# Consolidating the modulation-weight loads and semaphores, and replacing shared closure state in the PE slot scheduler of an adaLN attention and LoRA block

A Trainium2 kernel in raw Bass, reviewed for correctness before it was run.

## The reference

~~~python
import numpy as np
import jax
import jax.numpy as jnp
def _softmax(x, axis=-1):
    return jax.nn.softmax(x, axis=axis)
def _gelu(x):
    return jax.nn.gelu(x, approximate=True)
def _silu(x):
    return jax.nn.silu(x)
def _sigmoid(x):
    return jax.nn.sigmoid(x)
def _layernorm(x, axis=-1, eps=1e-05):
    m = jnp.mean(x, axis=axis, keepdims=True)
    v = jnp.var(x, axis=axis, keepdims=True)
    return (x - m) / jnp.sqrt(v + eps)
def _scatter_add(tgt, idx, src, axis=0):
    return tgt.at[idx].add(src)
def _segment_sum(src, seg, n):
    return jax.ops.segment_sum(src, seg, n)
kernel_name = 'mk_adaln_d1_jaxref_r8_b2a806'
def setup_inputs(seed: int=0):
    np.random.seed(seed)
    _w = jnp.asarray
    def _L0_attn_setup():
        import jax, jax.numpy as jnp
        import numpy as np
        H = 32
        G = 8
        D = 128
        HID = 512
        THETA = 10000.0
        def _rope(x, pos):
            half = D // 2
            inv_freq = 1.0 / THETA ** (jnp.arange(0, half, dtype=jnp.float32) / half)
            ang = pos[:, None].astype(jnp.float32) * inv_freq[None, :]
            cos = jnp.cos(ang)[None, None]
            sin = jnp.sin(ang)[None, None]
            x1, x2 = (x[..., :half], x[..., half:])
            return jnp.concatenate([x1 * cos - x2 * sin, x1 * sin + x2 * cos], axis=-1)
        key = jax.random.key(seed)
        ks = jax.random.split(key, 9)
        s = 0.02
        return {'hidden_states': jax.random.normal(ks[0], (1, 256, HID), jnp.float32), 'Wq': jax.random.normal(ks[1], (HID, H * D), jnp.float32) * s, 'bq': jnp.zeros((H * D,), jnp.float32), 'Wk': jax.random.normal(ks[2], (HID, G * D), jnp.float32) * s, 'bk': jnp.zeros((G * D,), jnp.float32), 'Wv': jax.random.normal(ks[3], (HID, G * D), jnp.float32) * s, 'bv': jnp.zeros((G * D,), jnp.float32), 'Wo': jax.random.normal(ks[4], (H * D, HID), jnp.float32) * s, 'bo': jnp.zeros((HID,), jnp.float32)}
    _L0_attn_in = _L0_attn_setup()
    def _L0_ffn_setup():
        import jax, jax.numpy as jnp
        import numpy as np
        B, S, D_IN, D_OUT = (2, 256, 512, 512)
        E, K, R = (8, 2, 16)
        SCALING = 32.0 / 16.0
        key = jax.random.key(seed)
        ks = jax.random.split(key, 6)
        x = jax.random.normal(ks[0], (B, S, D_IN), dtype=jnp.float32)
        gate_w = jax.random.normal(ks[1], (E, D_IN), dtype=jnp.float32) * 0.02
        base_w = jax.random.normal(ks[2], (D_OUT, D_IN), dtype=jnp.float32) * 0.02
        base_b = jax.random.normal(ks[3], (D_OUT,), dtype=jnp.float32) * 0.02
        lora_A = jax.random.normal(ks[4], (E, R, D_IN), dtype=jnp.float32) * 0.02
        lora_B = jax.random.normal(ks[5], (E, D_OUT, R), dtype=jnp.float32) * 0.02
        return {'x': x, 'gate_w': gate_w, 'base_w': base_w, 'base_b': base_b, 'lora_A': lora_A, 'lora_B': lora_B}
    _L0_ffn_in = _L0_ffn_setup()
    _L0_c = _w((lambda *s: np.random.randn(*s).astype(np.float32) * 0.05)(2, 512))
    _L0_wmod = _w((lambda *s: np.random.randn(*s).astype(np.float32) * 0.05)(512, 6 * 512) * 512 ** (-0.5))
    _d = {'L0_attn_hidden_states': _L0_attn_in['hidden_states'], 'L0_attn_Wq': _L0_attn_in['Wq'], 'L0_attn_bq': _L0_attn_in['bq'], 'L0_attn_Wk': _L0_attn_in['Wk'], 'L0_attn_bk': _L0_attn_in['bk'], 'L0_attn_Wv': _L0_attn_in['Wv'], 'L0_attn_bv': _L0_attn_in['bv'], 'L0_attn_Wo': _L0_attn_in['Wo'], 'L0_attn_bo': _L0_attn_in['bo'], 'L0_ffn_gate_w': _L0_ffn_in['gate_w'], 'L0_ffn_base_w': _L0_ffn_in['base_w'], 'L0_ffn_base_b': _L0_ffn_in['base_b'], 'L0_ffn_lora_A': _L0_ffn_in['lora_A'], 'L0_ffn_lora_B': _L0_ffn_in['lora_B'], 'L0_c': _L0_c, 'L0_wmod': _L0_wmod}
    _x0 = _d['L0_attn_hidden_states']
    _d['L0_attn_hidden_states'] = jax.random.normal(jax.random.fold_in(jax.random.key(seed), 1), (2, 512, 512), dtype=_x0.dtype)
    del _x0
    return _d
def reference(L0_attn_hidden_states, L0_attn_Wq, L0_attn_bq, L0_attn_Wk, L0_attn_bk, L0_attn_Wv, L0_attn_bv, L0_attn_Wo, L0_attn_bo, L0_ffn_gate_w, L0_ffn_base_w, L0_ffn_base_b, L0_ffn_lora_A, L0_ffn_lora_B, L0_c, L0_wmod):
    def _L0_attn_ref(hidden_states, Wq, bq, Wk, bk, Wv, bv, Wo, bo):
        import jax, jax.numpy as jnp
        import numpy as np
        H = 32
        G = 8
        D = 128
        HID = 512
        THETA = 10000.0
        def _rope(x, pos):
            half = D // 2
            inv_freq = 1.0 / THETA ** (jnp.arange(0, half, dtype=jnp.float32) / half)
            ang = pos[:, None].astype(jnp.float32) * inv_freq[None, :]
            cos = jnp.cos(ang)[None, None]
            sin = jnp.sin(ang)[None, None]
            x1, x2 = (x[..., :half], x[..., half:])
            return jnp.concatenate([x1 * cos - x2 * sin, x1 * sin + x2 * cos], axis=-1)
        B, S, _ = hidden_states.shape
        R = H // G
        q = hidden_states @ Wq + bq
        k = hidden_states @ Wk + bk
        v = hidden_states @ Wv + bv
        q = q.reshape(B, S, H, D).transpose(0, 2, 1, 3)
        k = k.reshape(B, S, G, D).transpose(0, 2, 1, 3)
        v = v.reshape(B, S, G, D).transpose(0, 2, 1, 3)
        pos = jnp.arange(S)
        q = _rope(q, pos)
        k = _rope(k, pos)
        qg = q.reshape(B, G, R, S, D)
        scores = jnp.einsum('bgrsd,bgtd->bgrst', qg, k) / jnp.sqrt(jnp.float32(D))
        causal = jnp.tril(jnp.ones((S, S), dtype=bool))
        scores = jnp.where(causal[None, None, None], scores, jnp.finfo(scores.dtype).min)
        probs = jax.nn.softmax(scores, axis=-1)
        ctx = jnp.einsum('bgrst,bgtd->bgrsd', probs, v)
        ctx = ctx.reshape(B, H, S, D).transpose(0, 2, 1, 3).reshape(B, S, H * D)
        return ctx @ Wo + bo
    def _L0_ffn_ref(x, gate_w, base_w, base_b, lora_A, lora_B):
        import jax, jax.numpy as jnp
        import numpy as np
        B, S, D_IN, D_OUT = (2, 256, 512, 512)
        E, K, R = (8, 2, 16)
        SCALING = 32.0 / 16.0
        gate_logits = jnp.einsum('bsd,ed->bse', x, gate_w)
        weights, selected = jax.lax.top_k(gate_logits, K)
        weights = jax.nn.softmax(weights.astype(jnp.float32), axis=2).astype(x.dtype)
        result = jnp.einsum('bsd,od->bso', x, base_w) + base_b
        w_full = jnp.sum(jax.nn.one_hot(selected, E, dtype=x.dtype) * weights[..., None], axis=2)
        low = jnp.einsum('bsd,erd->ebsr', x, lora_A)
        lora_out = jnp.einsum('ebsr,eor,bse->bso', low, lora_B, w_full)
        result = result + SCALING * lora_out
        return result
    x = L0_attn_hidden_states
    mod = (_silu(L0_c) @ L0_wmod).reshape(L0_c.shape[0], 6, 1, -1)
    sa, ca, ga, sb, cb, gb = (mod[:, 0], mod[:, 1], mod[:, 2], mod[:, 3], mod[:, 4], mod[:, 5])
    ga = (2 * (ga >= 0) - 1) * jnp.maximum(jnp.abs(ga), 0.25)
    gb = (2 * (gb >= 0) - 1) * jnp.maximum(jnp.abs(gb), 0.25)
    h = _layernorm(x, axis=-1) * (1 + ca) + sa
    x = x + ga * _L0_attn_ref(h, L0_attn_Wq, L0_attn_bq, L0_attn_Wk, L0_attn_bk, L0_attn_Wv, L0_attn_bv, L0_attn_Wo, L0_attn_bo)
    h = _layernorm(x, axis=-1) * (1 + cb) + sb
    x = x + gb * _L0_ffn_ref(h, L0_ffn_gate_w, L0_ffn_base_w, L0_ffn_base_b, L0_ffn_lora_A, L0_ffn_lora_B)
    return x
_drawn_inputs = setup_inputs
def setup_inputs(seed=0):
    import zlib
    import numpy as np
    out = dict(_drawn_inputs(seed))
    spreads = {'L0_attn_bq': (0.0, 0.8),
     'L0_attn_bk': (0.0, 0.8),
     'L0_attn_bv': (0.0, 0.1),
     'L0_attn_bo': (0.0, 0.329)}
    factors = {'L0_attn_Wq': 8.0,
     'L0_attn_Wk': 8.0,
     'L0_attn_Wv': 3.457,
     'L0_ffn_gate_w': 5.123,
     'L0_ffn_base_b': 8.0,
     'L0_ffn_lora_A': 4.364,
     'L0_ffn_lora_B': 4.351}
    for name, (base, spread) in spreads.items():
        noise = np.random.default_rng([zlib.crc32(name.encode()), seed]).standard_normal(out[name].shape)
        drawn = base * np.exp(spread * noise) if base else spread * noise
        out[name] = jnp.asarray(drawn.astype(out[name].dtype))
    for name, factor in factors.items():
        out[name] = (out[name] * factor).astype(out[name].dtype)
    return out
~~~

## The kernel before

This version passed the check below.

Parts that the change does not touch are left out, as marked.

~~~python
from contextlib import ExitStack
import concourse.bass as bass
from concourse import mybir
B, S, HID = 2, 512, 512
H, G, D = 32, 8, 128
R = H // G
P = 128
KT = HID // P
NT = S // P
E, RANK = 8, 16
EPS = 1e-5
SCALE = float(D) ** -0.5
MASKED = -(2.0 ** 127)
SLOTS = B * NT
TRI = [0, 1, 3, 6, 10]
ITEMS = 2 + R
ROPES = 1 + R
K_, V_ = 0, 2
QS = [1, 3, 4, 5]
LORA_PAD = 256
NM = B * NT
V2 = [2, 3, 4, 5]
SPLIT_AT = {(0, 0): [0, 1], (0, 3): [2], (1, 0): [3, 4, 5]}
FILLS = [(2, 0, 2), (2, 0, 2), (2, 1, 2, 3), (3, 0, 1, 1, 3)]
WO_ORDER = [0, 3, 1, 2]
WO_POOL = 1
CTX_HALVES = [slice(0, 2 * P), slice(2 * P, 4 * P)]
F32 = mybir.dt.float32
F32R = mybir.dt.float32r
U32 = mybir.dt.uint32
ALU = mybir.AluOpType
ACT = mybir.ActivationFunctionType
def adaln_block(nc, x, Wq, Wk, Wv, Wo, bq, bk, bv, bo, gateT, baseT, base_b, loraAT, loraB, c, wmod,
                consts, iota8, out):
    ctx = ExitStack()
    with ctx:
        def sb(name, shape, dt=F32, stack=ctx):
            return stack.enter_context(nc.sbuf_tensor(name, shape, dt))
        def sem(name):
            return ctx.enter_context(nc.semaphore(name))
        const = sb("const", [P, 3 * S + P])
        cos = const[:, 0:S]
        sin = const[:, S:2 * S]
        mask = const[:, 2 * S:3 * S]
        ident = const[:, 3 * S:3 * S + P]
        acc = sb("acc", [P, B * NT, HID])
        cT = sb("cT", [P, B, KT])
        siluT = sb("siluT", [P, KT, B])
        modT = sb("modT", [P, 6, KT, B])
        stats = sb("stats", [P, B * NT, 6])
        mv = sb("mv", [P, B * NT, 2])
        var = sb("var", [P, B * NT])
        rstd = sb("rstd", [P, B * NT])
        half = sb("half", [P, B * NT])
        bq_sb = sb("bq_sb", [P, H])
        bk_sb = sb("bk_sb", [P, G])
        bv_sb = sb("bv_sb", [P, G])
        negmax = sb("negmax", [P, 2, R])
        rowsum = sb("rowsum", [P, 2, R])
        rinv = sb("rinv", [P, 2, R])
        gw = sb("gw", [P, KT, E])
        io8 = sb("io8", [P, E])
        top = sb("top", [P, 8])
# ... lines 64 to 67 left out
        size = sb("size", [P, 2, KT * B])
        PS = [ctx.enter_context(nc.psum_tensor(f"bank{k}", [P, 512], F32)) for k in range(8)]
        s_bank = [PS[0], PS[1], PS[2], PS[0]]
        pt_bank = [PS[3], PS[4]]
        ctx_bank = PS[5]
        A_, B_ = PS[6], PS[7]
        s_x = [sem(f"s_x{b}") for b in range(B)]
        s_ident = sem("s_ident")
        s_const, s_c, s_bias, s_bo = sem("s_const"), sem("s_c"), sem("s_bias"), sem("s_bo")
        s_wm = [sem(f"s_wm{k}") for k in range(2)]
        s_rawk, s_rawv, s_rawq, s_rawo = sem("s_rawk"), sem("s_rawv"), sem("s_rawq"), sem("s_rawo")
        s_expc, s_silu = sem("s_expc"), sem("s_silu")
        s_modp, s_mod = sem("s_modp"), sem("s_mod")
        s_half, s_var, s_rstd = sem("s_half"), sem("s_var"), sem("s_rstd")
        s_dve = sem("s_dve")
        s_xn, s_xnT, s_ht, s_hhi, s_hlo = sem("s_xn"), sem("s_xnT"), sem("s_ht"), sem("s_hhi"), sem("s_hlo")
        s_whi, s_wlo, s_wohi, s_wolo = sem("s_whi"), sem("s_wlo"), sem("s_wohi"), sem("s_wolo")
        s_wolo_pool = sem("s_wolo_pool")
        s_proj, s_rope, s_rot, s_qkhi, s_qklo = sem("s_proj"), sem("s_rope"), sem("s_rot"), sem("s_qkhi"), sem("s_qklo")
        s_vt, s_vtr, s_vhi, s_vlo = sem("s_vt"), sem("s_vtr"), sem("s_vhi"), sem("s_vlo")
        s_scores, s_negmax, s_exp, s_rinv, s_prob = sem("s_scores"), sem("s_negmax"), sem("s_exp"), sem("s_rinv"), sem("s_prob")
        s_pt, s_pthi, s_ptlo = sem("s_pt"), sem("s_pthi"), sem("s_ptlo")
        s_ctx, s_ctxhi, s_ctxlo, s_o, s_acc = sem("s_ctx"), sem("s_ctxhi"), sem("s_ctxlo"), sem("s_o"), sem("s_acc")
        t_x = [sem(f"t_x{m}") for m in range(NM)]
        t_wm = [sem(f"t_wm{v}") for v in V2]
        t_base, t_la, t_lb, t_gw, t_bb = sem("t_base"), sem("t_la"), sem("t_lb"), sem("t_gw"), sem("t_bb")
        t_modcopy, t_mod, t_ncol, t_bc, t_bcd = sem("t_modcopy"), sem("t_mod"), sem("t_ncol"), sem("t_bc"), sem("t_bcd")
        t_lahi, t_lalo, t_lbhi, t_lblo = sem("t_lahi"), sem("t_lalo"), sem("t_lbhi"), sem("t_lblo")
        t_basehi, t_baselo, t_gbb = sem("t_basehi"), sem("t_baselo"), sem("t_gbb")
        t_pool = sem("t_pool")
        t_gated, t_var, t_rstd, t_xn, t_xT = sem("t_gated"), sem("t_var"), sem("t_rstd"), sem("t_xn"), sem("t_xT")
        t_h, t_hhi, t_hlo, t_gate, t_low = sem("t_h"), sem("t_hhi"), sem("t_hlo"), sem("t_gate"), sem("t_low")
        t_diff, t_e, t_lw, t_lwT, t_lwhi, t_lwlo = (sem("t_diff"), sem("t_e"), sem("t_lw"), sem("t_lwT"),
                                                    sem("t_lwhi"), sem("t_lwlo"))
        t_y, t_prod, t_out, t_outlast, t_done = sem("t_y"), sem("t_prod"), sem("t_out"), sem("t_outlast"), sem("t_done")
        with ExitStack() as attn:
            hThi = sb("hThi", [P, KT, B * S], F32R, attn)
            hTlo = sb("hTlo", [P, KT, B * S], F32R, attn)
            wqkv = {hl: sb(f"wqkv{hl}", [P, ITEMS, KT, P], F32R, attn) for hl in ("hi", "lo")}
            wo = {hl: sb(f"wo{hl}", [P, R, HID], F32R, attn) for hl in ("hi", "lo")}
            rawk = sb("rawk", [P, KT, P], F32, attn)
            rawv = sb("rawv", [P, KT, P], F32, attn)
            rawq = sb("rawq", [P, KT, R * P], F32, attn)
            rawo = sb("rawo", [P, R, HID], F32, attn)
            qkhi = sb("qkhi", [P, 2, ROPES, S], F32R, attn)
            qklo = sb("qklo", [P, 2, ROPES, S], F32R, attn)
# ... lines 114 to 124 left out
            HT = 3
# ... lines 126 to 144 left out
            RING = len(ring)
            def h2(m):
                return ring[m % RING].rearrange("p (f n) -> p f n", f=KT)
            def h2s(hl, m):
# ... lines 149 to 165 left out
            def wait_raw(eng, g, k):
                eng.wait_ge(s_rawk if k == K_ else s_rawv if k == V_ else s_rawq, 16 * g + 16)
            def slot(g, b, i):
                return g * SLOTS + (NT * b + i)
# ... lines 170 to 180 left out
            def ahead(g, b, i, last):
                if last and b == 1:
                    return [], B_
                if i == NT - 1:
                    return ([] if last else [(g + 1, b, K_, A_), (g + 1, b, QS[0], B_)]), A_
                gn, bn = (g, 1) if b == 0 else (g + 1, 0)
                return {0: ([(gn, bn, V_, B_)], A_),
                        1: ([(gn, bn, QS[1], B_)], A_),
                        2: ([(gn, bn, QS[2], B_), (gn, bn, QS[3], A_)], B_)}[i]
            def late(g, b, i, last):
                if i == 0 and not (last and b == 1):
                    return ((g, 1) if b == 0 else (g + 1, 0)) + (QS[0],)
                if i == 3 and not (last and b == 1):
                    return ((g, 1) if b == 0 else (g + 1, 0)) + (QS[3],)
                return None
            def last_group(g):
                return isinstance(g, int) and g == G - 1
            def bc_before(b, i):
                return min(max(NT * b + i - 1, 0), 2 * B)
            def rope_no(k):
                return 0 if k == K_ else 1 + QS.index(k)
            def parity(b, r):
                return (b * ROPES + r) % 2
            main = attn.enter_context(nc.Block())
            @main.sync
            def _(sp):
                xv = x.rearrange("b (t p) n -> b p t n", p=P)
                sp.dma_start(cT[:, :, :], c.rearrange("b (p t) -> p b t", t=KT)).then_inc(s_c, 16)
                wms = wmod.rearrange("(p t) n -> p t n", t=KT)
                sp.dma_start(rawo[:, :, :], wms[:, :, 0:HID]).then_inc(s_wm[0], 16)
                for h, part in enumerate(wmt[1]):
                    sp.dma_start(part, wms[:, 2 * h:2 * h + 2, HID:2 * HID]).then_inc(s_wm[1], 16)
                sp.dma_start(acc[:, 0:NT, :], xv[0]).then_inc(s_x[0], 16)
                sp.dma_start(const[:, 3 * S:], consts[:, 3 * S:]).then_inc(s_ident, 16)
                sp.dma_start(bq_sb[:, :], bq).then_inc(s_bias, 16)
                sp.dma_start(bk_sb[:, :], bk).then_inc(s_bias, 16)
                sp.dma_start(bv_sb[:, :], bv).then_inc(s_bias, 16)
                sp.dma_start(rawk[:, :, :], Wk[0]).then_inc(s_rawk, 16)
                sp.dma_start(rawq[:, :, :], Wq[0]).then_inc(s_rawq, 16)
                sp.dma_start(rawv[:, :, :], Wv[0]).then_inc(s_rawv, 16)
                def wm_load(v, dst):
                    t = 0
                    for part in dst:
                        n = part.shape[1]
                        sp.dma_start(part, wms[:, t:t + n, v * HID:(v + 1) * HID]).then_inc(t_wm[v - 2], 16)
                        t += n
                sp.wait_ge(s_modp, 1)
                wm_load(2, wmt[2])
                sp.dma_start(acc[:, NT:2 * NT, :], xv[1]).then_inc(s_x[1], 16)
                sp.wait_ge(s_modp, 2)
                wm_load(3, wmt[3])
                sp.dma_start(const[:, 0:3 * S], consts[:, 0:3 * S]).then_inc(s_const, 16)
                sp.wait_ge(s_xnT, KT)
                wm_load(5, wmt[5])
                sp.wait_ge(s_modp, 3)
                wm_load(4, wmt[4])
                sp.wait_ge(s_modp, 5)
                sp.dma_start(rawo[:, :, :], Wo[0]).then_inc(s_rawo, 16)
                sp.wait_ge(s_xnT, B * KT)
                for t in range(B * NT):
                    sp.dma_start(acc[:, t, :], bo.broadcast_to([P, HID])).then_inc(s_bo, 16)
                def loads(g):
                    sp.wait_ge(s_wlo, g * ITEMS + ITEMS)
                    sp.dma_start(rawk[:, :, :], Wk[bass.ds(g + 1, 1)]).then_inc(s_rawk, 16)
                    sp.dma_start(rawv[:, :, :], Wv[bass.ds(g + 1, 1)]).then_inc(s_rawv, 16)
                    sp.dma_start(rawq[:, :, :], Wq[bass.ds(g + 1, 1)]).then_inc(s_rawq, 16)
                    sp.wait_ge(s_wolo, g * (R - 1) + (R - 1))
                    sp.wait_ge(s_wolo_pool, g + 1)
                    sp.dma_start(rawo[:, :, :], Wo[bass.ds(g + 1, 1)]).then_inc(s_rawo, 16)
                with sp.Fori(0, G - 1) as g:
                    loads(g)
# ... lines 252 to 254 left out
                def x_load(m):
                    sp.dma_start(xs[m], xt[m]).then_inc(t_x[m], 16)
                sp.wait_ge(s_wlo, G * ITEMS)
                sp.dma_start(baser[:, :, :], baseT.rearrange("(t p) n -> p t n", p=P)).then_inc(t_base, 16)
                sp.dma_start(gw[:, :, :], gateT.rearrange("(t p) n -> p t n", p=P)).then_inc(t_gw, 16)
                sp.dma_start(io8[:, :], iota8.broadcast_to([P, E])).then_inc(t_gw, 16)
                sp.wait_ge(s_wolo, G * (R - 1))
# ... lines 262 to 267 left out
                x_load(2)
                sp.dma_start(bb, base_b.broadcast_to([P, HID])).then_inc(t_bb, 16)
                x_load(3)
                sp.wait_ge(t_lalo, 1)
# ... lines 272 to 285 left out
            def _(pe):
                def three(out, whi, wlo, xhi, xlo, start, stop):
                    nc.tensor.matmul(out, whi, xhi, start=start, stop=False)
                    nc.tensor.matmul(out, whi, xlo, start=False, stop=False)
                    return nc.tensor.matmul(out, wlo, xhi, start=False, stop=stop)
                def project(g, b, k, bank, tiles=range(KT)):
                    if tiles[0] == 0:
                        pe.wait_ge(s_wlo, g * ITEMS + (k + 1))
                    for t in tiles:
                        last = three(bank[:, :], wqkv["hi"][:, k, t, :], wqkv["lo"][:, k, t, :],
                                     hThi[:, t, b * S:(b + 1) * S], hTlo[:, t, b * S:(b + 1) * S],
                                     t == 0, t == KT - 1)
                    if tiles[-1] == KT - 1:
                        last.then_inc(s_proj, 1)
                def turn_v(g, b):
                    pe.wait_ge(s_vt, unit(g, b) + 1)
                    for t in range(NT):
                        last = nc.tensor.transpose(pt_bank[1][:, t * P:(t + 1) * P], vt[:, t * P:(t + 1) * P], ident)
                    last.then_inc(s_vtr, 1)
                def scores(g, b, i, h, first=False):
                    n = slot(g, b, i)
                    if i == 0:
                        pe.wait_ge(s_qklo, unit(g, b) * ROPES + (h + 2))
                    if last_group(g) and h == 1 and bc_before(b, i - 1):
                        pe.wait_ge(t_bcd, bc_before(b, i - 1))
                    if not first or h == 3:
                        pe.wait_ge(s_exp, {0: n * R, 1: n * R - 2, 2: n * R - 1, 3: n * R + 1}[h])
                    w = max(2, i + 1) * P
                    q = slice(i * P, (i + 1) * P)
                    three(s_bank[h][:, 0:w], qkhi[:, b, 1 + h, q], qklo[:, b, 1 + h, q],
                          qkhi[:, b, 0, 0:w], qklo[:, b, 0, 0:w], True, True).then_inc(s_scores, 1)
                def turn(g, b, i, j):
                    if j == 0:
                        pe.wait_ge(s_prob, slot(g, b, i) * R + R)
                    if j == 1 and i == 1 and vt_ahead:
                        pe.wait_ge(s_vlo, unit(g, b) + 2)
                    if j >= 2:
                        pe.wait_ge(s_ptlo, pts(g, b, i) + (j - 1))
                    for h in range(R):
                        last = nc.tensor.transpose(pt_bank[j % 2][:, h * P:(h + 1) * P],
                                                   prob[i % 2][:, h, j * P:(j + 1) * P], ident)
                    last.then_inc(s_pt, 1)
                def values(g, b, i, tiles):
                    if last_group(g) and b == 1 and tiles[0] == 0:
                        pe.wait_ge(t_h, KT * (i + 1))
                    for j in tiles:
                        pe.wait_ge(s_ptlo, pts(g, b, i) + (j + 1))
                        last = three(ctx_bank[:, :], vhi[:, b, j, :], vlo[:, b, j, :],
                                     pthi[:, j, :], ptlo[:, j, :], j == 0, j == i)
                    if tiles[-1] == i:
                        last.then_inc(s_ctx, 1)
                def output(g, b, i, bank, between=None):
                    for n, h in enumerate(WO_ORDER if (b, i) == (0, 0) else range(R)):
                        pe.wait_ge(s_ctxlo, slot(g, b, i) * 2 + (h // 2 + 1))
                        if (b, i) == (0, 0):
                            if n == WO_POOL:
                                pe.wait_ge(s_wolo_pool, g + 1)
                            else:
                                pe.wait_ge(s_wolo, g * (R - 1) + (n + 1 if n < WO_POOL else n))
                        if n == 1 and between is not None:
                            pe.wait_ge(s_ctxlo, slot(g, b, i) * 2 + 2)
                            turn_rows(between)
                        last = three(bank[:, :], ctxhi[:, h * P:(h + 1) * P], ctxlo[:, h * P:(h + 1) * P],
                                     wo["hi"][:, h, :], wo["lo"][:, h, :], n == 0, n == R - 1)
                    last.then_inc(s_o, 1)
                def bank_free(g, b, i, what):
                    n, ropes = slot(g, b, i), (unit(g, b) + 1) * ROPES
                    if what == "out":
                        if i <= 1 or (b == 1 and not items):
                            pe.wait_ge(s_acc, n + 1)
                        elif i == 2:
                            pe.wait_ge(s_rope, ropes + 4)
                        else:
                            pe.wait_ge(s_rope, ropes + (ROPES + 1 if items else ROPES))
                    elif what == V_:
                        pe.wait_ge(s_rope, ropes + 2)
                    elif what == QS[1]:
                        pe.wait_ge(s_vt, unit(g, b) + 2)
                    elif what == QS[2]:
                        pe.wait_ge(s_rope, ropes + 3)
                    elif what == K_:
                        pe.wait_ge(s_rope, ropes + 5)
                    else:
                        pe.wait_ge(s_acc, n + 1)
                def vector(v):
                    pe.wait_ge(s_wm[v] if v < 2 else t_wm[v - 2], 16 * len(wmt[v]))
                    each = KT // len(wmt[v])
                    for f in range(KT):
                        for t in range(KT):
                            last = nc.tensor.matmul(modp[:, (v * KT + f) * B:(v * KT + f + 1) * B],
                                                    wmt[v][t // each][:, t % each, f * P:(f + 1) * P],
                                                    siluT[:, t, :], start=t == 0, stop=t == KT - 1)
                    last.then_inc(s_modp, 1)
                pe.wait_ge(s_silu, 1)
                vector(0)
                vector(1)
                pe.wait_ge(s_ident, 16)
                def turn_x(b):
                    for f in range(KT):
# ... lines 385 to 389 left out
                        for t in range(NT):
                            src = (prob[1] if b == 0 else acc)[:, b * NT + t, f * P:(f + 1) * P]
                            last = nc.tensor.transpose(PS[m % 4][:, t * P:(t + 1) * P], src, ident)
                        last.then_inc(s_xnT, 1)
                turn_x(0)
# ... lines 395 to 421 left out
                def broadcast(b, i):
                    pe.wait_ge(s_exp, (slot(G - 1, b, i) + 1) * R + 2)
                    pe.wait_ge(t_ncol, bc_before(b, i) + 1)
                    for f in range(KT):
                        last = nc.tensor.matmul(bc_bank[:, f * P:(f + 1) * P], ncol[:, f, :], ident,
                                                start=True, stop=True)
                    last.then_inc(t_bc, 1)
                def turn_rows(m):
                    pe.wait_ge(t_xn, m + 1)
                    for f in range(KT):
                        last = nc.tensor.transpose(xT_bank[m][:, f * P:(f + 1) * P],
                                                   xs[m][:, f * P:(f + 1) * P], ident)
                    last.then_inc(t_xT, 1)
                def low_rank(m):
                    if m == 0:
                        pe.wait_ge(t_gw, 32)
                        pe.wait_ge(s_acc, slot(G - 1, 1, 0) + 1)
                    elif m < NT:
                        pe.wait_ge(t_prod, m)
                    elif m == NT + 3:
                        pe.wait_ge(t_lwlo, NT + 1)
                    pe.wait_ge(t_h, KT * (m + 1))
                    bank = low_bank[m]
                    for t in range(KT):
                        last = nc.tensor.matmul(bank[:, LORA_PAD:LORA_PAD + E], h2(m)[:, t, :], gw[:, t, :],
                                                start=t == 0, stop=t == KT - 1)
                    last.then_inc(t_gate, 1)
                    if m == 0:
                        pe.wait_ge(t_lalo, 1)
                    pe.wait_ge(t_hlo, m + 1)
                    for t in range(KT):
                        last = three(bank[:, 0:LORA_PAD], h2s("hi", m)[:, t, :], h2s("lo", m)[:, t, :],
                                     la["hi"][:, t, :], la["lo"][:, t, :], t == 0, t == KT - 1)
                    last.then_inc(t_low, 1)
                def turn_low(m):
                    pe.wait_ge(t_lw, m + 1)
                    if m < NT:
                        pe.wait_ge(s_acc, slot(G - 1, 1, m) + 2)
                    nc.tensor.transpose(lwT_bank[m][:, 3 * P:4 * P], lw(m), ident).then_inc(t_lwT, 1)
                def linear(m, tiles=range(KT)):
                    if m == 0:
# ... lines 463 to 469 left out
                        three(y_bank[m][:, :], h2s("hi", m)[:, t, :], h2s("lo", m)[:, t, :],
                              base["hi"][:, t, :], base["lo"][:, t, :], t == 0, False)
                def experts(m):
                    if m == 0:
                        pe.wait_ge(t_lblo, 1)
                    pe.wait_ge(t_lwlo, m + 1)
                    three(y_bank[m][:, :], lws("hi", m), lws("lo", m), lb["hi"], lb["lo"], False, True)\
                        .then_inc(t_y, 1)
                def slots(g, b, i, last):
                    nonlocal items, vt_ahead
                    second = last and b == 1
                    items, obank = ahead(g, b, i, last)
                    vt_ahead = not (last and b == 1)
                    nxt = following(g, b, i)
                    more = not (last and (b, i) == (B - 1, NT - 1))
                    parts = [(item, t) for item in items for t in range(KT)]
                    def fill(n):
                        for item, t in parts[:n]:
                            if t == 0:
                                bank_free(g, b, i, item[2])
                            project(*item, range(t, t + 1))
                        del parts[:n]
                    def fill_rows(step, m):
                        if second and m >= 0:
                            step(m)
                    def score(h):
                        if more:
                            scores(*nxt, h)
                    score(0)
# ... lines 499 to 513 left out
                        fill(FILLS[i][2])
                    fill_rows(linear, i - 1)
                    values(g, b, i, range(0, min(i + 1, 2)))
                    fill_rows(experts, i - 1)
                    if i >= 2:
                        fill(FILLS[i][-2])
                        values(g, b, i, range(2, i + 1))
                    fill(FILLS[i][-1])
                    fill_rows(low_rank, i)
                    bank_free(g, b, i, "out")
                    if second:
                        rows = i + 1
                        if i >= 1:
                            pe.wait_ge(t_lwlo, i)
                    else:
                        rows = 0 if last and i == NT - 1 else None
                    output(g, b, i, obank, rows)
                    if items and items[0][2] == V_:
                        turn_v(items[0][0], items[0][1])
                    if last and bc_before(*following(g, b, i)[1:]) > bc_before(b, i) and more:
                        broadcast(b, i)
                items, vt_ahead = [], True
                with pe.Fori(0, G - 1) as g:
                    for b in range(B):
                        for i in range(NT):
                            slots(g, b, i, False)
                for b in range(B):
                    for i in range(NT):
                        slots(G - 1, b, i, True)
                low_rank(NT)
                turn_low(NT - 1)
# ... lines 545 to 547 left out
                for m in range(NT, NM):
                    if m + 1 < NM:
# ... lines 550 to 554 left out
                        linear(m, range(2, KT))
                    else:
                        linear(m)
                        turn_low(m)
                    experts(m)
            @main.scalar
            def _(act):
                def whi(g, k):
                    wait_raw(act, g, k)
                    nc.scalar.activation(wqkv["hi"][:, k, :, :], raw_item(k), ACT.Copy).then_inc(s_whi, 1)
# ... lines 565 to 568 left out
                def v_copy(g, b):
                    act.wait_ge(s_proj, unit(g, b) * ITEMS + (V_ + 1))
                    nc.scalar.activation(vt[:, :], A_[:, :] if prologue else B_[:, :], ACT.Identity,
                                         bias=bv_sb[:, bass.ds(g, 1)]).then_inc(s_vt, 1)
# ... lines 573 to 595 left out
                def modulate_rows(m):
# ... lines 597 to 607 left out
                    for f in range(KT):
                        nc.scalar.activation(h2(m)[:, f, :], xT_bank[m][:, f * P:(f + 1) * P], ACT.Identity,
                                             bias=modT[:, 3, f, b:b + 1], scale=modT[:, 4, f, b:b + 1])\
                            .then_inc(t_h, 1)
                    act.wait_ge(t_h, KT * (m + 1))
                    if m >= RING:
                        act.wait_ge(t_y, m - RING + 1)
                    nc.scalar.activation(h2s("hi", m), h2(m), ACT.Copy).then_inc(t_hhi, 1)
                def gate_exp(m):
                    act.wait_ge(t_diff, m + 1)
# ... lines 618 to 649 left out
                def slots(g, b, i, last):
                    items, _ = ahead(g, b, i, last)
                    nxt = following(g, b, i)
                    more = not (last and (b, i) == (B - 1, NT - 1))
                    left = late(g, b, i, last)
                    second = last and b == 1
                    def exp(h):
                        if more:
                            exponent(*nxt, h)
                    def ctx_high():
                        act.wait_ge(s_ctx, slot(g, b, i) + 1)
                        nc.scalar.activation(ctxhi[:, :], ctx_bank[:, :], ACT.Copy).then_inc(s_ctxhi, 1)
                    def wo_high(h):
                        if (b, i) == (0, 0):
                            if h == WO_ORDER[0]:
                                act.wait_ge(s_rawo, 16 * g + 16)
                                act.wait_ge(s_acc, g * SLOTS + 1)
                            nc.scalar.activation(wo["hi"][:, h, :], rawo[:, h, :], ACT.Copy).then_inc(s_wohi, 1)
                    if left:
                        qk_high(*left)
                    exp(0)
                    pt_high(g, b, i, 0)
# ... lines 672 to 679 left out
                    if (b, i) == (0, 0):
                        ctx_high()
                        wo_high(WO_ORDER[2])
                    if i == 3:
                        pt_high(g, b, i, 2)
                    exp(3)
                    if i >= 2:
                        pt_high(g, b, i, i)
                    wo_high(WO_ORDER[3])
                    def next_weights():
                        for k in ([] if last else SPLIT_AT.get((b, i), [])):
                            act.wait_ge(s_proj, g * (2 * ITEMS) + (ITEMS + k + 1))
                            whi(g + 1, k)
                    if i == 3:
                        next_weights()
                    if last and more and 0 < bc_before(b, i) < bc_before(*nxt[1:]):
                        repeat(bc_before(b, i))
                    if (b, i) != (0, 0):
                        ctx_high()
                    if second:
                        gate_exp(i)
                    if last and (b, i) in ((0, 1), (0, 2)):
                        act.wait_ge(s_proj, (G * B - 1) * ITEMS)
                        base_high(2 * i - 2)
                        base_high(2 * i - 1)
                    if last and (b, i) == (0, 3):
                        act.wait_ge(s_proj, G * B * ITEMS)
                        act.wait_ge(t_la, 16)
                        nc.scalar.activation(la["hi"][:, :, 0:P], lar, ACT.Copy).then_inc(t_lahi, 1)
# ... lines 709 to 711 left out
                    if second:
                        modulate_rows(i + 1)
                    if items and items[0][2] == V_:
                        v_copy(items[0][0], items[0][1])
                        next_weights()
                        v_high(items[0][0], items[0][1])
                        if last:
# ... lines 719 to 743 left out
            def _(pool):
                def wlow(g, k):
                    pool.wait_ge(s_whi, g * ITEMS + (k + 1))
                    nc.gpsimd.tensor_tensor(wqkv["lo"][:, k, :, :], raw_item(k),
                                            wqkv["hi"][:, k, :, :].bitcast(F32), ALU.subtract).then_inc(s_wlo, 1)
# ... lines 749 to 864 left out
            def _(dve):
                chain = [0]
                def link(ins):
                    chain[0] += 1
                    ins.then_inc(s_dve, 1)
                    dve.wait_ge(s_dve, chain[0])
                def rope(g, b, k, bank):
                    r = rope_no(k)
                    q = parity(b, r)
                    item = unit(g, b) * ROPES + r
                    if not (isinstance(g, int) and g == 0 and b == 0 and r < 2):
                        dve.wait_ge(s_qklo, item - 1)
                    dve.wait_ge(s_proj, unit(g, b) * ITEMS + (k + 1))
                    if k == K_:
                        lo, hi = bk_sb[0:64, bass.ds(g, 1)], bk_sb[64:128, bass.ds(g, 1)]
# ... lines 880 to 883 left out
                    nc.vector.scalar_tensor_tensor(out=ropeA[:, q, :], in0=bank[:, :], scalar=both, in1=cos,
                                                   op0=ALU.add, op1=ALU.mult)
                    nc.vector.scalar_tensor_tensor(out=ropeB[0:64, q, :], in0=bank[64:128, :], scalar=hi,
                                                   in1=sin[64:128, :], op0=ALU.add, op1=ALU.mult)
                    nc.vector.scalar_tensor_tensor(out=ropeB[64:128, q, :], in0=bank[0:64, :], scalar=lo,
                                                   in1=sin[0:64, :], op0=ALU.add, op1=ALU.mult).then_inc(s_rope, 1)
                def v_low(g, b):
# ... lines 891 to 893 left out
                def maximum(g, b, i, h):
                    w = (i + 1) * P
                    dve.wait_ge(s_scores, slot(g, b, i) * R + (h + 1))
                    dve.nop(nofuse=True)
                    nc.vector.tensor_tensor_reduce(out=s_bank[h][:, 0:w], in0=s_bank[h][:, 0:w], in1=mask[:, S - w:S],
                                                   scale=-SCALE, scalar=3.0e38, op0=ALU.add, op1=ALU.min,
                                                   accum_out=negmax[:, i % 2, h:h + 1]).then_inc(s_negmax, 1)
                def invert(g, b, i, pair):
                    dve.wait_ge(s_exp, slot(g, b, i) * R + (2 * pair + 2))
                    nc.vector.reciprocal(rinv[:, i % 2, 2 * pair:2 * pair + 2],
                                         rowsum[:, i % 2, 2 * pair:2 * pair + 2]).then_inc(s_rinv, 1)
                def pt_low(g, b, i, j):
                    dve.wait_ge(s_pthi, pts(g, b, i) + (j + 1))
                    nc.vector.tensor_tensor(ptlo[:, j, :], pt_bank[j % 2][:, :], pthi[:, j, :].bitcast(F32),
                                            ALU.subtract).then_inc(s_ptlo, 1)
                def copy_vectors():
                    dve.wait_ge(s_modp, 2 + len(V2))
                    nc.vector.tensor_copy(modT[:, 2:6, :, :].rearrange("p v f b -> p (v f b)"),
                                          modp[:, 2 * KT * B:6 * KT * B]).then_inc(t_modcopy, 1)
                    dve.wait_ge(t_modcopy, 1)
                    nc.vector.tensor_scalar(modT[:, 4, :, :], modT[:, 4, :, :], 1.0, None, ALU.add)
                    m = modT[:, 2:6:3, :, :].rearrange("p v f b -> p v (f b)")
                    link(nc.vector.tensor_scalar(sign[:, :, :], m, 0.0, 2.0, ALU.is_ge, ALU.mult))
                    link(nc.vector.tensor_scalar(sign[:, :, :], sign[:, :, :], -1.0, None, ALU.add))
                    link(nc.vector.tensor_tensor(size[:, :, :], sign[:, :, :], m, ALU.mult))
                    link(nc.vector.tensor_scalar(size[:, :, :], size[:, :, :], 0.25, None, ALU.max))
# ... lines 920 to 937 left out
                def rows_low(m):
                    dve.wait_ge(t_hhi, m + 1)
                    nc.vector.tensor_tensor(h2s("lo", m), h2(m), h2s("hi", m).bitcast(F32),
                                            ALU.subtract).then_inc(t_hlo, 1)
                def route(m):
                    dve.wait_ge(t_low, m + 1)
                    if m == 0:
                        dve.wait_ge(t_gw, 32)
# ... lines 946 to 1007 left out
                layer_norm(0)
                dve.wait_ge(s_modp, 2)
                nc.vector.tensor_copy(modT[:, 0, :, :].rearrange("p f b -> p (f b)"), modp[:, 0:KT * B])
                nc.vector.tensor_scalar(modT[:, 1, :, :].rearrange("p f b -> p (f b)"), modp[:, KT * B:2 * KT * B],
# ... lines 1012 to 1016 left out
                dve.wait_ge(s_const, 16)
                dve.wait_ge(s_modp, 4)
                rope(0, 0, K_, A_)
                rope(0, 0, QS[0], B_)
# ... lines 1021 to 1138 left out
def kernel(**inputs):
# ... lines 1140 to 1166 left out
    for name, v in arrays.items():
        v = np.ascontiguousarray(v)
        data[f"in_{name}"] = v
        args.append(nc.dram_tensor(f"in_{name}", v.shape, mybir.dt.from_np(v.dtype), kind="ExternalInput").ap())
    out = nc.dram_tensor("out", (B, S, HID), F32, kind="ExternalOutput").ap()
# ... lines 1172 to 1175 left out
~~~

## The change

The change tidies a hand-synchronised kernel without altering its schedule. All six modulation vectors go through one loader `wm_load(v)` and one semaphore list `s_wm`, with `VECTORS` replacing the split between two early vectors and `V2`. The PE helpers stop sharing mutable `items` and `vt_ahead`: `bank_free` receives `items` as an argument, and `turn` derives its condition from `(g, b)`. The `t_gate` semaphore is dropped because `t_low` already covers the gate logits, and `next_weights` is defined beside the other ScalarE helpers.

~~~diff
--- before.py
+++ after.py
@@ -18,9 +18,9 @@
 K_, V_ = 0, 2
 QS = [1, 3, 4, 5]
 LORA_PAD = 256
 NM = B * NT
-V2 = [2, 3, 4, 5]
+VECTORS = 6
 SPLIT_AT = {(0, 0): [0, 1], (0, 3): [2], (1, 0): [3, 4, 5]}
 FILLS = [(2, 0, 2), (2, 0, 2), (2, 1, 2, 3), (3, 0, 1, 1, 3)]
 WO_ORDER = [0, 3, 1, 2]
 WO_POOL = 1
@@ -45,9 +45,9 @@
         ident = const[:, 3 * S:3 * S + P]
         acc = sb("acc", [P, B * NT, HID])
         cT = sb("cT", [P, B, KT])
         siluT = sb("siluT", [P, KT, B])
-        modT = sb("modT", [P, 6, KT, B])
+        modT = sb("modT", [P, VECTORS, KT, B])
         stats = sb("stats", [P, B * NT, 6])
         mv = sb("mv", [P, B * NT, 2])
         var = sb("var", [P, B * NT])
         rstd = sb("rstd", [P, B * NT])
@@ -73,9 +73,9 @@
         A_, B_ = PS[6], PS[7]
         s_x = [sem(f"s_x{b}") for b in range(B)]
         s_ident = sem("s_ident")
         s_const, s_c, s_bias, s_bo = sem("s_const"), sem("s_c"), sem("s_bias"), sem("s_bo")
-        s_wm = [sem(f"s_wm{k}") for k in range(2)]
+        s_wm = [sem(f"s_wm{v}") for v in range(VECTORS)]
         s_rawk, s_rawv, s_rawq, s_rawo = sem("s_rawk"), sem("s_rawv"), sem("s_rawq"), sem("s_rawo")
         s_expc, s_silu = sem("s_expc"), sem("s_silu")
         s_modp, s_mod = sem("s_modp"), sem("s_mod")
         s_half, s_var, s_rstd = sem("s_half"), sem("s_var"), sem("s_rstd")
@@ -88,16 +88,15 @@
         s_scores, s_negmax, s_exp, s_rinv, s_prob = sem("s_scores"), sem("s_negmax"), sem("s_exp"), sem("s_rinv"), sem("s_prob")
         s_pt, s_pthi, s_ptlo = sem("s_pt"), sem("s_pthi"), sem("s_ptlo")
         s_ctx, s_ctxhi, s_ctxlo, s_o, s_acc = sem("s_ctx"), sem("s_ctxhi"), sem("s_ctxlo"), sem("s_o"), sem("s_acc")
         t_x = [sem(f"t_x{m}") for m in range(NM)]
-        t_wm = [sem(f"t_wm{v}") for v in V2]
         t_base, t_la, t_lb, t_gw, t_bb = sem("t_base"), sem("t_la"), sem("t_lb"), sem("t_gw"), sem("t_bb")
         t_modcopy, t_mod, t_ncol, t_bc, t_bcd = sem("t_modcopy"), sem("t_mod"), sem("t_ncol"), sem("t_bc"), sem("t_bcd")
         t_lahi, t_lalo, t_lbhi, t_lblo = sem("t_lahi"), sem("t_lalo"), sem("t_lbhi"), sem("t_lblo")
         t_basehi, t_baselo, t_gbb = sem("t_basehi"), sem("t_baselo"), sem("t_gbb")
         t_pool = sem("t_pool")
         t_gated, t_var, t_rstd, t_xn, t_xT = sem("t_gated"), sem("t_var"), sem("t_rstd"), sem("t_xn"), sem("t_xT")
-        t_h, t_hhi, t_hlo, t_gate, t_low = sem("t_h"), sem("t_hhi"), sem("t_hlo"), sem("t_gate"), sem("t_low")
+        t_h, t_hhi, t_hlo, t_low = sem("t_h"), sem("t_hhi"), sem("t_hlo"), sem("t_low")
         t_diff, t_e, t_lw, t_lwT, t_lwhi, t_lwlo = (sem("t_diff"), sem("t_e"), sem("t_lw"), sem("t_lwT"),
                                                     sem("t_lwhi"), sem("t_lwlo"))
         t_y, t_prod, t_out, t_outlast, t_done = sem("t_y"), sem("t_prod"), sem("t_out"), sem("t_outlast"), sem("t_done")
         with ExitStack() as attn:
@@ -206,35 +205,34 @@
             def _(sp):
                 xv = x.rearrange("b (t p) n -> b p t n", p=P)
                 sp.dma_start(cT[:, :, :], c.rearrange("b (p t) -> p b t", t=KT)).then_inc(s_c, 16)
                 wms = wmod.rearrange("(p t) n -> p t n", t=KT)
-                sp.dma_start(rawo[:, :, :], wms[:, :, 0:HID]).then_inc(s_wm[0], 16)
-                for h, part in enumerate(wmt[1]):
-                    sp.dma_start(part, wms[:, 2 * h:2 * h + 2, HID:2 * HID]).then_inc(s_wm[1], 16)
+                def wm_load(v):
+                    t = 0
+                    for part in wmt[v]:
+                        n = part.shape[1]
+                        sp.dma_start(part, wms[:, t:t + n, v * HID:(v + 1) * HID]).then_inc(s_wm[v], 16)
+                        t += n
+                wm_load(0)
+                wm_load(1)
                 sp.dma_start(acc[:, 0:NT, :], xv[0]).then_inc(s_x[0], 16)
                 sp.dma_start(const[:, 3 * S:], consts[:, 3 * S:]).then_inc(s_ident, 16)
                 sp.dma_start(bq_sb[:, :], bq).then_inc(s_bias, 16)
                 sp.dma_start(bk_sb[:, :], bk).then_inc(s_bias, 16)
                 sp.dma_start(bv_sb[:, :], bv).then_inc(s_bias, 16)
                 sp.dma_start(rawk[:, :, :], Wk[0]).then_inc(s_rawk, 16)
                 sp.dma_start(rawq[:, :, :], Wq[0]).then_inc(s_rawq, 16)
                 sp.dma_start(rawv[:, :, :], Wv[0]).then_inc(s_rawv, 16)
-                def wm_load(v, dst):
-                    t = 0
-                    for part in dst:
-                        n = part.shape[1]
-                        sp.dma_start(part, wms[:, t:t + n, v * HID:(v + 1) * HID]).then_inc(t_wm[v - 2], 16)
-                        t += n
                 sp.wait_ge(s_modp, 1)
-                wm_load(2, wmt[2])
+                wm_load(2)
                 sp.dma_start(acc[:, NT:2 * NT, :], xv[1]).then_inc(s_x[1], 16)
                 sp.wait_ge(s_modp, 2)
-                wm_load(3, wmt[3])
+                wm_load(3)
                 sp.dma_start(const[:, 0:3 * S], consts[:, 0:3 * S]).then_inc(s_const, 16)
                 sp.wait_ge(s_xnT, KT)
-                wm_load(5, wmt[5])
+                wm_load(5)
                 sp.wait_ge(s_modp, 3)
-                wm_load(4, wmt[4])
+                wm_load(4)
                 sp.wait_ge(s_modp, 5)
                 sp.dma_start(rawo[:, :, :], Wo[0]).then_inc(s_rawo, 16)
                 sp.wait_ge(s_xnT, B * KT)
                 for t in range(B * NT):
@@ -316,9 +314,9 @@
                           qkhi[:, b, 0, 0:w], qklo[:, b, 0, 0:w], True, True).then_inc(s_scores, 1)
                 def turn(g, b, i, j):
                     if j == 0:
                         pe.wait_ge(s_prob, slot(g, b, i) * R + R)
-                    if j == 1 and i == 1 and vt_ahead:
+                    if j == 1 and i == 1 and not (last_group(g) and b == 1):
                         pe.wait_ge(s_vlo, unit(g, b) + 2)
                     if j >= 2:
                         pe.wait_ge(s_ptlo, pts(g, b, i) + (j - 1))
                     for h in range(R):
@@ -347,9 +345,9 @@
                             turn_rows(between)
                         last = three(bank[:, :], ctxhi[:, h * P:(h + 1) * P], ctxlo[:, h * P:(h + 1) * P],
                                      wo["hi"][:, h, :], wo["lo"][:, h, :], n == 0, n == R - 1)
                     last.then_inc(s_o, 1)
-                def bank_free(g, b, i, what):
+                def bank_free(g, b, i, items, what):
                     n, ropes = slot(g, b, i), (unit(g, b) + 1) * ROPES
                     if what == "out":
                         if i <= 1 or (b == 1 and not items):
                             pe.wait_ge(s_acc, n + 1)
@@ -367,9 +365,9 @@
                         pe.wait_ge(s_rope, ropes + 5)
                     else:
                         pe.wait_ge(s_acc, n + 1)
                 def vector(v):
-                    pe.wait_ge(s_wm[v] if v < 2 else t_wm[v - 2], 16 * len(wmt[v]))
+                    pe.wait_ge(s_wm[v], 16 * len(wmt[v]))
                     each = KT // len(wmt[v])
                     for f in range(KT):
                         for t in range(KT):
                             last = nc.tensor.matmul(modp[:, (v * KT + f) * B:(v * KT + f + 1) * B],
@@ -442,11 +440,10 @@
                         pe.wait_ge(t_lwlo, NT + 1)
                     pe.wait_ge(t_h, KT * (m + 1))
                     bank = low_bank[m]
                     for t in range(KT):
-                        last = nc.tensor.matmul(bank[:, LORA_PAD:LORA_PAD + E], h2(m)[:, t, :], gw[:, t, :],
-                                                start=t == 0, stop=t == KT - 1)
-                    last.then_inc(t_gate, 1)
+                        nc.tensor.matmul(bank[:, LORA_PAD:LORA_PAD + E], h2(m)[:, t, :], gw[:, t, :],
+                                         start=t == 0, stop=t == KT - 1)
                     if m == 0:
                         pe.wait_ge(t_lalo, 1)
                     pe.wait_ge(t_hlo, m + 1)
                     for t in range(KT):
@@ -475,19 +472,17 @@
                     pe.wait_ge(t_lwlo, m + 1)
                     three(y_bank[m][:, :], lws("hi", m), lws("lo", m), lb["hi"], lb["lo"], False, True)\
                         .then_inc(t_y, 1)
                 def slots(g, b, i, last):
-                    nonlocal items, vt_ahead
                     second = last and b == 1
                     items, obank = ahead(g, b, i, last)
-                    vt_ahead = not (last and b == 1)
                     nxt = following(g, b, i)
                     more = not (last and (b, i) == (B - 1, NT - 1))
                     parts = [(item, t) for item in items for t in range(KT)]
                     def fill(n):
                         for item, t in parts[:n]:
                             if t == 0:
-                                bank_free(g, b, i, item[2])
+                                bank_free(g, b, i, items, item[2])
                             project(*item, range(t, t + 1))
                         del parts[:n]
                     def fill_rows(step, m):
                         if second and m >= 0:
@@ -519,9 +514,9 @@
                         fill(FILLS[i][-2])
                         values(g, b, i, range(2, i + 1))
                     fill(FILLS[i][-1])
                     fill_rows(low_rank, i)
-                    bank_free(g, b, i, "out")
+                    bank_free(g, b, i, items, "out")
                     if second:
                         rows = i + 1
                         if i >= 1:
                             pe.wait_ge(t_lwlo, i)
@@ -531,9 +526,8 @@
                     if items and items[0][2] == V_:
                         turn_v(items[0][0], items[0][1])
                     if last and bc_before(*following(g, b, i)[1:]) > bc_before(b, i) and more:
                         broadcast(b, i)
-                items, vt_ahead = [], True
                 with pe.Fori(0, G - 1) as g:
                     for b in range(B):
                         for i in range(NT):
                             slots(g, b, i, False)
@@ -658,8 +652,12 @@
                             exponent(*nxt, h)
                     def ctx_high():
                         act.wait_ge(s_ctx, slot(g, b, i) + 1)
                         nc.scalar.activation(ctxhi[:, :], ctx_bank[:, :], ACT.Copy).then_inc(s_ctxhi, 1)
+                    def next_weights():
+                        for k in ([] if last else SPLIT_AT.get((b, i), [])):
+                            act.wait_ge(s_proj, g * (2 * ITEMS) + (ITEMS + k + 1))
+                            whi(g + 1, k)
                     def wo_high(h):
                         if (b, i) == (0, 0):
                             if h == WO_ORDER[0]:
                                 act.wait_ge(s_rawo, 16 * g + 16)
@@ -685,12 +683,8 @@
                     exp(3)
                     if i >= 2:
                         pt_high(g, b, i, i)
                     wo_high(WO_ORDER[3])
-                    def next_weights():
-                        for k in ([] if last else SPLIT_AT.get((b, i), [])):
-                            act.wait_ge(s_proj, g * (2 * ITEMS) + (ITEMS + k + 1))
-                            whi(g + 1, k)
                     if i == 3:
                         next_weights()
                     if last and more and 0 < bc_before(b, i) < bc_before(*nxt[1:]):
                         repeat(bc_before(b, i))
@@ -906,9 +900,9 @@
                     dve.wait_ge(s_pthi, pts(g, b, i) + (j + 1))
                     nc.vector.tensor_tensor(ptlo[:, j, :], pt_bank[j % 2][:, :], pthi[:, j, :].bitcast(F32),
                                             ALU.subtract).then_inc(s_ptlo, 1)
                 def copy_vectors():
-                    dve.wait_ge(s_modp, 2 + len(V2))
+                    dve.wait_ge(s_modp, VECTORS)
                     nc.vector.tensor_copy(modT[:, 2:6, :, :].rearrange("p v f b -> p (v f b)"),
                                           modp[:, 2 * KT * B:6 * KT * B]).then_inc(t_modcopy, 1)
                     dve.wait_ge(t_modcopy, 1)
                     nc.vector.tensor_scalar(modT[:, 4, :, :], modT[:, 4, :, :], 1.0, None, ALU.add)
~~~

## The check

The check is the build for the chip, then a run in the instruction-level simulator with its race detector on. The run must end, and the outputs must be finite and agree with the reference within bounds. The ways it can end:

A. it passes
B. a data race: two accesses to the same memory (SBUF, PSUM or DRAM) that nothing orders, a PSUM bank conflict among them
C. a semaphore race: a wait that different increments can meet, or an increment or clear that is not ordered with a wait and can change what the wait sees
D. deadlock or hang: instructions wait on each other for ever, whether the build finds the cycle, the simulator stops, or the run times out
E. NaN or inf turns up in an output or on the way
F. wrong values: finite, but they differ from the reference by more than the check allows
G. a read of memory that was never written or still holds another tile's data, or an access out of bounds
H. the build refuses the kernel: no space, an operand or instruction that the hardware rules do not allow, or a check of the builder such as low-precision accumulation
I. the chip stops the program with an error

## The review, before the run

**Modulation loads.** `wm_load(v)` writes the parts of `wmt[v]` and adds 16 per part to `s_wm[v]`. `vector(v)` waits `pe.wait_ge(s_wm[v], 16 * len(wmt[v]))`. Writer and reader use the same index, each vector is loaded once, and the wait is for the full total, so no partial count can satisfy it.
- Vector 0 was `rawo[:, :, :]` from `wms[:, :, 0:HID]`. If `wmt[0]` is that one part, n = 4 gives `wms[:, 0:4, 0:512]`, the same transfer.
- Vector 1 used `2 * h:2 * h + 2`. With two parts of second dimension 2, t runs 0, 2 and the slices match. `each = KT // len(wmt[v])` = 2 in `vector` agrees with that layout.
- The definition of `wmt` is not shown. The loader was already used for vectors 2 to 5 with `part.shape[1]`, and `wmt[1]` parts already went straight to `dma_start`. Only `wmt[0]` is newly handed to a DMA. A bare tensor handle there, instead of an access pattern, would be a build error.

**Reuse of the staging buffers.** The waits `s_modp` 1, 2, 3, 5 and `s_xnT` KT stand before the same loads as before, and the DMA order on the queue is unchanged. `copy_vectors` waits for `VECTORS` = 6, which equals the old 2 + 4.

**`t_gate` removed.** The gate matmuls write columns 256 to 263 of `low_bank[m]`. `route` waits `dve.wait_ge(t_low, m + 1)`, and `t_low` is raised by the last low-rank matmul, issued later on the same engine. The Trainium skill page "TensorE: Matmul & The Clock Gate" says matmuls start and complete in program order, so that increment covers the gate results. The kernel relies on the same property in `turn`, where only the last transpose increments. The low-rank group's `start` clears accumulate bits, not data, after the gate group has closed, as before. No PE wait depended on `t_gate` in the visible code. A waiter in the hidden head of `modulate_rows`, protecting `h2(m)` when the ring is reused, would now be an undefined name, not a silent race.

**`vt_ahead`.** It was `not (last and b == 1)`, set at the start of each slot. The replacement is `not (last_group(g) and b == 1)`, consulted only for `i == 1, j == 1`. Inside `Fori(0, G - 1)` g never equals G - 1 and `last` is False. In the unrolled tail g is the int 7 and `last` is True. If `turn` were called for the following slot, reaching i = 1 means coming from i = 0 with the same g and b, so the values still agree. The prologue ran before `vt_ahead` was assigned, so it cannot have reached this term.

**`items`.** `slots` assigns it once from `ahead` and never changes it; `fill` deletes only from `parts`. Both visible calls of `bank_free` pass it in the new position.
- Slots with last, b = 1: `[]`, so "out" waits `s_acc` ≥ n + 1, as before.
- Last, b = 0, i = 3: `[]`, so "out" waits `ropes + ROPES`, as before.
- Ordinary i = 3: non-empty, so `ropes + ROPES + 1`, as before.

A hidden call with the old argument count would fail at build.

**`next_weights`.** Only the definition moves. Both calls, under `i == 3` and after `v_copy`, stay in place, so the order of `s_whi` increments is the same.

**Semaphore budget and numerics.** Two plus four become six, and one is dropped, so the count falls by one. No arithmetic, dtype or layout changes.

**Least trust.** The undisplayed uses of removed names (`V2`, `t_wm`, `t_gate`, `vt_ahead`) and the form of `wmt[0]`. Every visible use is converted, and each remaining risk is a loud build failure.

Chances: A 94%, B 1%, C 0.5%, D 1%, E 0.3%, F 0.7%, G 0.5%, H 1.8%, I 0.2%.

Forecast: A

## The result

The version passed the check.

## Why

The change leaves the emitted instructions and waits as they were, apart from the dropped `t_gate` increment in `low_rank` and the semaphores that the loads of vectors 2 to 5 are counted on. The run passed with the race detector on.

**Loads of the modulation vectors.** `wm_load(v)` adds 16 to `s_wm[v]` per part, and `vector(v)` waits `pe.wait_ge(s_wm[v], 16 * len(wmt[v]))`. That is the full total on a semaphore used for one vector only.

The definition of `wmt` is left out, but its length for vector 0 follows from the version before. One DMA added 16 to `s_wm[0]`, and the wait was already 16 times `len(wmt[0])`. A longer list would have hung, so there is one part and `each` is 4.

For vector 1, two parts of two rows give t = 0 and 2, the old slices. Without `t += n`, both parts would hold rows 0:2, and vector 1 would be finite and wrong (not run).

**Staging buffers used again.** The waits on `s_modp` 1, 2, 3, 5 and on `s_xnT` still stand before the same loads. `VECTORS` is 6, the old 2 + 4 in `copy_vectors`. Had the wait become 4, it would no longer itself have covered the columns of `modp` that the last two vectors write.

**`t_gate` dropped.** The diff removes its declaration and its increment and edits no wait on it. The build then succeeded, so no executed code waited on it.

The reader of the gate logits, `route`, waits `dve.wait_ge(t_low, m + 1)`. The last low-rank matmul raises `t_low`, and it is issued after the gate matmuls on the same engine. The Trainium skill page "TensorE: Matmul & The Clock Gate" states that matmuls complete in program order, so this increment covers the gate group. Dropping `t_low` and keeping `t_gate` would have exposed the low-rank result to an early read.

**`items` passed as an argument.** `bank_free` uses it to choose a wait. In an ordinary slot with i = 3 the list holds two items, so "out" waits `ropes + ROPES + 1`. The extra one is the rope of `(g + 1, b, K_, A_)`, whose bank `A_` the output matmuls are about to overwrite.

Passing `parts` would have been the natural slip. `fill` deletes from it, and `FILLS[3]` sums to 8, the whole of two items times four tiles. The list would be empty at "out". For b = 0 the wait would be one short (not run).

**`vt_ahead` replaced.** The old value was `not (last and b == 1)`. In the `Fori`, `last` is False and `last_group(g)` cannot hold, since g stops before 7. In the tail g is the int 7 and both forms depend on b alone. A call of `turn` for the following slot with i = 1 comes from i = 0 of the same g and b.

**`next_weights` moved.** Only the definition moved. The two calls keep their places, so `s_whi` still rises in the order k = 0 to 5 that `wlow` counts on.

**Not settled.** No run isolates any one edit. The layout of `wmt` for vectors 2 to 5 and the guards in the left-out lines are covered only by the pass as a whole.

## On a chip

The simulator pass does not show timing on silicon. The Trainium skill page "PSUM — Partial Sum Buffer" says that two engines on one bank and quadrant at once raise an error, so the gate and low-rank reads still rest on the `t_low` wait there. The change adds no new cross-engine overlap in the code shown, and no chip run is shown.

## The review in hindsight

The forecast was right. The deciding step was to compare old and new wait values case by case: the three cases of "out" in `bank_free`, the two regions of g for `last_group`, and 2 + 4 against `VECTORS`. It also saw that every leftover use of a removed name would fail loudly at build.

One point was left more open than the text required. "If `wmt[0]` is that one part" could have been narrowed: the old code added 16 once and waited `16 * len(wmt[v])`, and that version passed, so the length is one. The search for a hidden `t_gate` waiter could not be closed this way: the diff edits no such wait while removing the name, but it took the build to show that none was left. The review treated it as a build risk, which was sound.

It also did not say why `items` must be the untouched list rather than `parts` if the old waits are to stay, beyond noting that `fill` deletes only from `parts`. That is where a small slip could have changed a wait.

## What to carry to other kernels

When shared mutable state in a kernel builder becomes an argument or a derived condition, tabulate old and new values for each region of the loop, the unrolled tail included, and check that the object passed is not one that an earlier call empties. When a semaphore is removed, find the wait its reader still has and check that it waits on an increment raised by an engine instruction known to complete after the producer. A version that passed bounds unseen lengths: a wait cannot have asked for more than the increments that were issued.
